# A change to a kernel

A Trainium2 kernel in raw Bass. Each change is traced through the code before it is run; then its result is given, and at the end why.

## The inputs

From the reference program:

~~~python
kernel_name = 'mk_adaln_d2_jaxref_r8_8c9f8e'
~~~

The reference program's inputs, by name, type and shape:

~~~text
L0_attn_x: float32 [8, 512, 128]
L0_attn_Wc_down: float32 [128, 64]
L0_attn_Wq_up: float32 [64, 128]
L0_attn_Wkv_up: float32 [64, 16]
L0_attn_Wc_proj: float32 [128, 128]
L0_ffn_Wr: float32 [128, 8]
L0_ffn_W1: float32 [8, 128, 512]
L0_ffn_b1: float32 [8, 512]
L0_ffn_W2: float32 [8, 512, 128]
L0_ffn_b2: float32 [8, 128]
L0_c: float32 [8, 128]
L0_wmod: float32 [128, 768]
L1_attn_W_qkv: float32 [128, 384]
L1_attn_ln_gamma: float32 [8]
L1_attn_ln_beta: float32 [8]
L1_attn_W_proj: float32 [128, 128]
L1_attn_b_proj: float32 [128]
L1_ffn_W_r: float32 [128, 128]
L1_ffn_W_k: float32 [128, 128]
L1_ffn_W_v: float32 [128, 128]
L1_ffn_mu_r: float32 [128]
L1_ffn_mu_k: float32 [128]
L1_c: float32 [8, 128]
L1_wmod: float32 [128, 768]
~~~

## The kernel

This version passes the check below. Parts that the changes do not touch are left out, as marked.

~~~python
from contextlib import ExitStack
import concourse.bass as bass
from concourse import mybir
F32 = mybir.dt.float32
BF16 = mybir.dt.bfloat16
I32 = mybir.dt.int32
ALU = mybir.AluOpType
ACT = mybir.ActivationFunctionType
AX_X = mybir.AxisListType.X
P = 128
NB, T, D = 8, 512, 128
NT = T // P
NTILE = NB * NT
NH, DH = 16, 8
LAT = 64
NE, DI = 8, 512
CAP = 1024
NC_DI = DI // P
NS = CAP // P
ROW = D + NE
EPS = 1e-5
# ... lines 22 to 32 left out
NCH = 6
# ... lines 34 to 40 left out
NGRP = len(GROUPS)
HEAD_STEPS, BODY_STEPS = 1, 8
SLOTS = 4
def spread_groups():
# ... lines 45 to 47 left out
    acc = 0
# ... lines 49 to 87 left out
def program(nc, ctx, ins, out):
    def sb(name, shape, dt=F32):
        return ctx.enter_context(nc.sbuf_tensor(name, shape, dt))
# ... lines 91 to 99 left out
        return nc.dram_tensor(name, shape, dt, kind="Internal").ap()
# ... lines 101 to 112 left out
    X = sb("X", [P, NTILE, D])
# ... lines 114 to 118 left out
    modT = sb("modT", [P, 2, NCH, NB])
# ... lines 120 to 123 left out
    WT = sb("WT", [P, 3, D])
    GG = sb("GG", [P, NB, D])
    WPG = sb("WPG", [P, NB, D])
    WVG = sb("WVG", [P, NB, D])
    BPG = sb("BPG", [P, NB, D])
    m1 = sb("m1", [P, 2])
# ... lines 130 to 134 left out
    mu = sb("mu", [P, 2])
# ... lines 136 to 161 left out
    xn = sb0("xn", [P, NT, D])
    hT = sb0("hT", [P, T])
# ... lines 164 to 180 left out
    mv2 = sb0("mv2", [P, NT, 2])
    ve2 = sb0("ve2", [P, NT])
    rs2 = sb0("rs2", [P, NT])
    xn2 = sb0("xn2", [P, NT, D])
# ... lines 185 to 203 left out
    S = {n: sem("a0_" + n) for n in names}
# ... lines 205 to 233 left out
    def link(eng, s, ins):
        chains[id(s)] = chains.get(id(s), 0) + 1
        ins.then_inc(s, 1)
        eng.wait_ge(s, chains[id(s)])
    def barrier(eng, k):
        eng.drain().then_inc(s_phase, 1)
        eng.wait_ge(s_phase, 5 * k)
    def bc(ap, shape):
        return ap.to_broadcast(shape)
    def tensor_part(pe):
# ... lines 244 to 305 left out
        def maxima(n, groups):
            for o, k in groups:
# ... lines 308 to 311 left out
                G = NGRP * b + k
# ... lines 313 to 315 left out
                if G >= 2:
                    pe.wait_ge(S["red_done"], G - 1)
# ... lines 318 to 323 left out
        def misc(kind, b):
# ... lines 325 to 332 left out
            elif kind == "k":
                pe.wait_ge(S["misc_free"], M0.full(("hT", b)))
# ... lines 335 to 428 left out
    def scalar_part(act):
        act.wait_ge(s_w, 16 * len(first_weights))
        nc.scalar.activation(sT_e[:, :, :], cT[:, :, :], ACT.Exp, scale=-1.0).then_inc(s_mod_e, 1)
        act.wait_ge(s_downT, 1)
        nc.scalar.activation(downT[:, :], bank[0][0:LAT, 0:P], ACT.Copy).then_inc(s_downT_cp, 1)
        act.wait_ge(s_fold, 1)
        nc.scalar.activation(w_fold[:, :], bank[1][:, 0:D + 2 * DH], ACT.Copy).then_inc(s_fold_cp, 1)
        def full(u):
            act.wait_ge(S["misc_full"], M0.full(u))
        def misc(kind, b):
            m = ps_misc
            if kind == "hT":
# ... lines 441 to 443 left out
                nc.scalar.activation(hT[:, :], m[:, :], ACT.Identity, bias=modT[:, 0, 0, b:b + 1],
                                     scale=modT[:, 0, 1, b:b + 1]).then_inc(S["misc_free"], 1)
            elif kind == "q":
# ... lines 447 to 449 left out
                nc.scalar.activation(qs[:, 0, :], m[:, :], ACT.Copy).then_inc(S["q1_rdy"], 1)
            elif kind == "k":
# ... lines 452 to 454 left out
                nc.scalar.activation(ks[:, 0, :], m[:, 0:P], ACT.Copy).then_inc(S["k1_rdy"], 1)
            elif kind == "h2" and b < LB - 2:
# ... lines 457 to 459 left out
                nc.scalar.activation(h2T[:, :], m[:, :], ACT.Copy).then_inc(S["misc_free"], 1)
        def y_out(Y):
# ... lines 462 to 467 left out
            nc.scalar.activation(ysb[Y % 2][:, :], ps_y[:, :], ACT.Copy).then_inc(S["y_ev"], 1)
        for n in range(-LEAD, NB + TAIL):
            for s in range(NSTEP):
                t = NSTEP * n + s
                if 0 <= n < NB:
                    for half in range(2):
                        act.wait_ge(S["sT_full"], 2 * t + half + 1)
                        if t >= 2:
                            act.wait_ge(S["pv_done"], t - 1)
                        nc.scalar.activation(PR[t % 2][:, 2 * half:2 * half + 2, :],
                                             ps_s[half][:, :].rearrange("p (a f) -> p a f", a=2), ACT.Exp,
                                             scale=DH ** -0.5).then_inc(S["exp_done"], 1)
# ... lines 480 to 490 left out
        for (lo, hi), done in zip(TILES, (10, 15)):
# ... lines 492 to 494 left out
    def vector_part(dve):
        def lk(ins):
            link(dve, s_dve, ins)
# ... lines 498 to 509 left out
        def modulation_columns():
            dve.wait_ge(s_modps, 1)
            lk(nc.vector.tensor_copy(modT[:, 0, 0:2, :].rearrange("p c b -> p (c b)"), ps_y[:, 0:2 * NB]))
            nc.vector.tensor_scalar_add(modT[:, 0, 1, :], modT[:, 0, 1, :], 1.0).then_inc(s_modT, 1)
# ... lines 514 to 613 left out
        def last_rows(g, bank_, done):
# ... lines 615 to 618 left out
            nc.vector.tensor_tensor(yrows[:, g, :].rearrange("p (j l d) -> p l j d", j=4, l=4), v4[:, :, :, 0:DH],
                                    bc(r4.unsqueeze(3), [P, 4, 4, DH]), ALU.mult).then_inc(tl_dve, 1)
# ... lines 621 to 652 left out
        for n in range(-LEAD, NB + TAIL):
            for s in range(NSTEP):
                for o, k in CHUNKS[s]:
                    b = n + o
                    if 0 <= b < NB:
                        g, hs = GROUPS[k]
                        G = NGRP * b + k
                        w = P * (g + 1)
                        dve.wait_ge(S["mx_full"], G + 1)
# ... lines 662 to 664 left out
                        nc.vector.tensor_reduce(MX[b % 2][:, c:c + len(hs)],
                                                ps_mx[G % 2][:, 0:len(hs) * w].rearrange("p (x w) -> p x w", w=w),
                                                AX_X, ALU.max).then_inc(S["red_done"], 1)
# ... lines 668 to 674 left out
                if 0 <= b < LB - 1 and s == 0:
                    dve.wait_ge(S["misc_free"], M0.full(("pj", b)))
# ... lines 677 to 694 left out
                if n == LB and s == 6:
                    b = LB - 1
                    dve.wait_ge(S["misc_free"], M0.full(("pj", b)))
# ... lines 698 to 734 left out
    def gpsimd_part(pool):
        def lk(ins):
            link(pool, s_pool, ins)
        lk(nc.gpsimd.memset(ident[:, :], 0.0))
        lk(nc.gpsimd.affine_select(out=ident[:, :], in_=ident[:, :], compare_op=ALU.not_equal, fill=1.0, base=0,
                                   pattern=[[-1, P]], channel_multiplier=1))
        lk(nc.gpsimd.memset(identb[:, :], 0.0))
        lk(nc.gpsimd.affine_select(out=identb[:, :], in_=identb[:, :], compare_op=ALU.not_equal, fill=1.0, base=0,
                                   pattern=[[-1, P]], channel_multiplier=1))
        lk(nc.gpsimd.memset(maskT[:, :], 0.0))
        lk(nc.gpsimd.affine_select(out=maskT[:, :], in_=maskT[:, :], compare_op=ALU.is_ge, fill=-BIG, base=0,
                                   pattern=[[-1, P]], channel_multiplier=1))
# ... lines 747 to 778 left out
        for n in range(-LEAD, NB + TAIL):
            for s in range(NSTEP):
                b = n + 2
                if 0 <= b < NB and s == 0:
# ... lines 783 to 785 left out
                    if b >= 1:
                        pool.wait_ge(S["misc_full"], M0.full(("hT", b - 1)))
# ... lines 788 to 821 left out
                if 0 <= b < LB and s == 6:
                    pool.wait_ge(DS["yt_in"], 16 * (b + 1))
                    pool.wait_ge(DS["rl_in"], 16 * (b + 1))
                    if b >= 1:
                        pool.wait_ge(S["misc_full"], M0.full(("pj", b - 1)))
# ... lines 827 to 829 left out
        def last_rstd(lo, hi):
            lk(nc.gpsimd.tensor_scalar(ve2[:, lo:hi], mv2[:, lo:hi, 1], EPS, None, ALU.add))
            nc.gpsimd.tensor_tensor(rs2[:, lo:hi], ve2[:, lo:hi], neghalf[:, lo:hi], ALU.pow).then_inc(tl_rs, 1)
        pool.wait_ge(S["mv2_rdy"], LB)
        last_rstd(0, NT)
        for (lo, hi), done in zip(TILES, (5, 11)):
# ... lines 836 to 838 left out
    def sync_part(sp):
# ... lines 840 to 859 left out
        for n in range(-LEAD, NB + TAIL):
            for s in range(NSTEP):
# ... lines 862 to 879 left out
                if 0 <= b < LB and s == 4:
# ... lines 881 to 886 left out
                    sp.dma_start(rl[:, :], bass.AP(r.tensor, 0, [[T, NH], [0, DH], [1, T]])).then_inc(DS["rl_in"], 16)
# ... lines 888 to 940 left out
                if 0 <= n < NB and s == 9:
                    for dst, src in late_weights[n::NB]:
                        sp.dma_start(dst, src, allow_slow_non_contiguous=True).then_inc(s_lw, 16)
                    if n == 0:
                        sp.dma_start(d_acc.rearrange("(i p) d -> p i d", p=P),
                                     bc(zrow[:, :].unsqueeze(1), [P, NTILE, D])).then_inc(s_lw, 16)
# ... lines 947 to 966 left out
    g.modT = modT
# ... lines 968 to 976 left out
    g.mu = mu
# ... lines 978 to 988 left out
    g.WT, g.GG, g.WPG, g.WVG, g.BPG, g.m1, g.gmean = WT, GG, WPG, WVG, BPG, m1, gmean
# ... lines 990 to 1013 left out
def moe(nc, ctx, g):
    ph = ExitStack()
    def sb(name, shape, dt=F32):
        return ph.enter_context(nc.sbuf_tensor(name, shape, dt))
    def sem(name):
        return ctx.enter_context(nc.semaphore(name))
    def bc(ap, shape):
        return ap.to_broadcast(shape)
    NG = P // NE
    NR = NE - 1
    ITS = (0, 0, 0, 1, 2, 3, 4, 5, 6, 7, 0)
# ... lines 1025 to 1058 left out
    A = sb("A", [P, NE, NTILE, 2 * NS], BF16)
# ... lines 1060 to 1099 left out
    def link(eng, s, ins):
        g.chains[id(s)] = g.chains.get(id(s), 0) + 1
        ins.then_inc(s, 1)
        eng.wait_ge(s, g.chains[id(s)])
    def gpsimd_part(pool):
        def lk(ins):
            link(pool, s_pool, ins)
        pool.wait_ge(b2_in, 16)
        pool.wait_ge(gb_cp, 1)
        nc.gpsimd.tensor_tensor(b2g[:, :], gbT[:, :], bc(b2T[:, 0:1], [P, NB]), ALU.mult).then_inc(b2g_rdy, 1)
# ... lines 1110 to 1138 left out
    def vector_part(dve):
        def lk(ins):
            link(dve, s_dve, ins)
        V = nc.vector
# ... lines 1143 to 1151 left out
        with dve.Fori(0, DIGITS // UNROLL) as q:
            for x in range(UNROLL):
# ... lines 1154 to 1167 left out
                V.tensor_tensor(cand[:, :], nxt[:, :], bc(take[:, 0:1], [P, 3]), ALU.bitwise_or).then_inc(rnd, 1)
# ... lines 1169 to 1171 left out
        V.tensor_copy(thb[:, :], bc(thr[:, :].bitcast(F32), [P, P])).then_inc(r_sel, 1)
# ... lines 1173 to 1175 left out
        V.tensor_tensor(gt[:, :, :], g.SC[:, :, :], bc(TH[:, :].unsqueeze(2), full3), ALU.is_gt).then_inc(r_sel, 1)
        V.tensor_tensor(eq[:, :, :], g.SC[:, :, :], bc(TH[:, :].unsqueeze(2), full3), ALU.is_equal).then_inc(r_sel, 1)
# ... lines 1178 to 1205 left out
        def onehot(rx):
# ... lines 1207 to 1209 left out
            V.tensor_tensor(R[rx % 2][:, :, :], bc(ps_r[:, 0:P].unsqueeze(1), [P, NTILE, P]),
                            bc(slotf[:, rx + 1, :].unsqueeze(2), [P, NTILE, P]), ALU.is_equal).then_inc(R_rdy, 1)
# ... lines 1212 to 1234 left out
        for it in range(LOOP, len(ITS)):
# ... lines 1236 to 1257 left out
            V.scalar_tensor_tensor(g.WVG[:, j, :], gate[2], 0.5, g.WT[:, 2, :], ALU.mult, ALU.mult).then_inc(gg_cp, 1)
# ... lines 1259 to 1262 left out
    def tensor_part(pe):
        T_ = nc.tensor
# ... lines 1265 to 1268 left out
        T_.transpose(ps_l[:, 0:NB], g.modR[:, 0, 5 * D:6 * D], g.ident[0:NB, 0:NB]).then_inc(gb_ps, 1)
# ... lines 1270 to 1342 left out
        for r in range(DIGITS):
# ... lines 1344 to 1347 left out
            T_.matmul(ps_r[:, 0:3], group, cnt[:, :], start=True, stop=True).then_inc(sum_rdy, 1)
        pe.wait_ge(r_sel, THR_ROWS)
        T_.transpose(ps_r[:, P:2 * P], thb[:, :], g.ident[:, :]).then_inc(r_ps, 1)
        flat = lambda t: t[:, :, :].rearrange("p e t -> p (e t)")
        pe.wait_ge(r_sel, IS_ABOVE)
        T_.matmul(ps_r[:, 256:512], ones[:, :], flat(gt), start=True, stop=True).then_inc(r_ps, 1)
# ... lines 1354 to 1356 left out
        T_.matmul(ps_l[:, 256:512], ones[:, :], flat(eq), start=True, stop=True).then_inc(r_ps, 1)
# ... lines 1358 to 1362 left out
        T_.matmul(ps_r[:, P:P + 1], upper, ones[:, 0:1], start=True, stop=True).then_inc(r_ps, 1)
        pe.wait_ge(r_sel, SELECTED)
        T_.matmul(ps_x[1][:, 0:256], upm, flat(sel), start=True, stop=True)
        T_.matmul(ps_x[1][:, 256:512], ones[:, :], flat(sel), start=True, stop=True).then_inc(r_ps, 1)
# ... lines 1367 to 1404 left out
    def scalar_part(act):
        act.wait_ge(gb_ps, 1)
        nc.scalar.activation(gbT[:, :], ps_l[:, 0:NB], ACT.Copy).then_inc(gb_cp, 1)
        def rows_copy(rx, h):
# ... lines 1409 to 1411 left out
            nc.scalar.activation(XT[rx % 2][:, 512 * h:512 * h + 512], ps_x[h][:, :], ACT.Copy).then_inc(x_cp, 1)
        def gelu(it, h):
            if it >= 1:
                act.wait_ge(o_ps, 2 * it - 1 + h)
            for c in range(NC_DI):
                u = NC_DI * (2 * it + h) + c
                act.wait_ge(h_ps, u + 1)
                nc.scalar.activation(H[h][:, c, :], ps_h[u % 2][:, :], ACT.Gelu,
                                     bias=g.b1T[:, ITS[it], c:c + 1]).then_inc(h_cp, 1)
        def out_copy(it, h):
            e = ITS[it]
            act.wait_ge(o_ps, 2 * it + h + 1)
            if e:
                if e >= 2:
                    act.wait_ge(oT_ps, 2 * (e - 2) + h + 1)
                nc.scalar.activation(OT[h][:, :], ps_o[h][:, :], ACT.Identity, bias=b2T[:, e:e + 1]).then_inc(o_cp, 1)
            else:
                c = CHUNK_OF[it]
                b = 2 * c + h
                nc.scalar.activation(YD[:, CAP * c + 512 * h:CAP * c + 512 * h + 512], ps_o[h][:, :], ACT.Identity,
                                     bias=b2g[:, b:b + 1], scale=gbT[:, b:b + 1]).then_inc(o_cp, 1)
        act.wait_ge(b2g_rdy, 1)
        for it in range(len(ITS)):
# ... lines 1435 to 1441 left out
            if it == LOOP - 1:
                act.wait_ge(wT_ps, 1)
                nc.scalar.activation(g.WT[:, :, :], ps_l[:, 0:3 * D].rearrange("p (k d) -> p k d", d=D), ACT.Copy
# ... lines 1445 to 1462 left out
NU = 2 * NT
HU = NH // 2
DV = DH + 1
SB = 3
LAG = 2
RSQRT_MAGIC = float(0x5F3759DF)
# ... lines 1469 to 1495 stand in the diff
def parts(kind):
    for x, r in TILES_OF.items():
        if kind[len(kind) - 1:] == x and x:
            return kind[:len(kind) - 1], x, r[0], r[1]
    return kind, "", 0, NT
SLOTS1 = range(-NU * LEAD1, NU * (NB + TAIL1))
AT1 = {U: [] for U in SLOTS1}
for _kind in MISC_ORDER:
    for _x in TILES_OF:
# ... lines 1505 to 1507 left out
def at1(kind, U):
    return [b for b in range(NB) if step1(kind, b) == U]
def late1(kind, U):
    return [(b, x) for b in range(NB) for x in TILES_OF if step1(kind + x, b) == U]
DVE_HEADS, ACT_HEADS = (0, 1, 2, 3, 4), (5, 6, 7)
def block1(nc, ctx, g, out):
    ph = ExitStack()
    def sb(name, shape, dt=F32):
        return ph.enter_context(nc.sbuf_tensor(name, shape, dt))
    def sem(name):
        return ctx.enter_context(nc.semaphore(name))
    def bc(ap, shape):
        return ap.to_broadcast(shape)
    X, modT, ident = g.X, g.modT, g.ident
    wqk = g.w_qkv[:, 0:2 * D]
    GG, WPG, WVG, BPG, WT, m1 = g.GG, g.WPG, g.WVG, g.BPG, g.WT, g.m1
# ... lines 1524 to 1527 left out
    t1 = sb("t1", [P, 2, T])
    xm = sb("xm", [P, 2, T])
    head = sb("head", [P, NH])
# ... lines 1531 to 1533 left out
    yrow = [sb(f"yrow{i}", [P, 2 * P]) for i in range(2)]
    mv = [g.bmv, sb("bmv1", [P, NT, 2])]
    ve = [g.bve, sb("bve1", [P, NT])]
    rs = [g.brs, sb("brs1", [P, NT])]
    xn = [sb(f"bxn{i}", [P, NT, D]) for i in range(2)]
# ... lines 1539 to 1548 stand in the diff
    PB = [sb(f"PB{i}", [P, 512]) for i in range(3)]
    PT = [sb(f"PT{i}", [P, 512]) for i in range(2)]
    rcp = sb("rcp", [P, 2, NH])
    YN = sb("YN", [P, NT, D])
    yT = sb("yT", [P, T])
    stat2 = sb("bstat2", [P, NT, 6])
    mv2 = sb("bmv2", [P, NT, 2])
# ... lines 1556 to 1562 stand in the diff
    OU = sb("OU", [P, NT, D])
    ps = [ph.enter_context(nc.psum_tensor(f"b1ps{i}", [P, 512], F32)) for i in range(8)]
# ... lines 1565 to 1571 stand in the diff
    first_keys, head_rdy = sem("b1_first_keys"), sem("b1_head_mask")
    acc_in, o_st = [sem(f"b1_acc_in{i}") for i in range(2)], sem("b1_out_stored")
    s_dve, s_pool = g.s_dve, g.s_pool
    M = Misc([x for U in SLOTS1 for x in AT1[U]], 3)
    def link(eng, s, ins):
        g.chains[id(s)] = g.chains.get(id(s), 0) + 1
        ins.then_inc(s, 1)
        eng.wait_ge(s, g.chains[id(s)])
    def keys_loaded(b):
        return 16 * NH * (b // 2 + b % 2)
# ... lines 1582 to 1585 left out
    def full(eng, u):
        eng.wait_ge(S[f"misc_full{M.bank(u)}"], M.full(u))
    def free(u):
        return S[f"misc_free{M.bank(u)}"]
    def evacuated(eng, u):
        eng.wait_ge(free(u), M.full(u))
    def rows(b, lo=0, hi=NT):
        return X[:, NT * b + lo:NT * b + hi, :]
    def turn(b, x):
        return b + 1 + (x == "B")
    def norm_stats(lk, src, st, m_, rdy, n=NT):
        V = nc.vector
        for i in range(n):
            last = V.bn_stats(st[:, i, :], src[:, i, :])
        lk(last)
# ... lines 1601 to 1608 stand in the diff
            lk(eng.tensor_scalar(w_, w_, -0.5, 1.5, ALU.mult, ALU.add))
            last = eng.tensor_tensor(y_, y_, w_, ALU.mult)
            if step < 2:
                lk(last)
        last.then_inc(S["rq"], 1)
    def first_rows(dve):
        V = nc.vector
        def lk(ins):
            link(dve, s_dve, ins)
        dve.wait_ge(acc_in[0], 16)
        lk(V.tensor_tensor(AC[0][:, :, :], AC[0][:, :, :], bc(GG[:, 0:1, :], [P, NT, D]), ALU.mult))
        lk(V.tensor_tensor(rows(0), rows(0), AC[0][:, :, :], ALU.add))
        norm_stats(lk, rows(0), stat, mv[0], S["mv"])
    def first_root(pool):
        G = nc.gpsimd
        pool.wait_ge(S["mv"], 1)
        link(pool, s_pool, G.tensor_scalar(ve[0][:, :], mv[0][:, :, 1], EPS, None, ALU.add))
        G.tensor_tensor(rs[0][:, :], ve[0][:, :], g.neghalf[:, :], ALU.pow).then_inc(S["rs"], 1)
# ... lines 1627 to 1633 left out
    def tensor_part(pe):
        T_ = nc.tensor
        def misc(kind, b):
# ... lines 1637 to 1639 left out
            c0, c1 = P * lo, P * hi
            if M.full(u) >= 2:
                pe.wait_ge(free(u), M.full(u) - 1)
            if kind == "hT":
                pe.wait_ge(S["xn"], b + 1)
                for i in range(NT):
                    last = T_.transpose(m[:, P * i:P * i + P], xn[b % 2][:, i, :], ident[:, :])
            elif kind[:2] == "qk":
                i = int(kind[2])
                evacuated(pe, ("hT", b))
                T_.matmul(m[:, 0:2 * D], hT[:, P * i:P * i + P], wqk, start=True, stop=True)
                for w in range(2):
                    for h2 in range(2):
                        last = T_.matmul(m[64 * h2:64 * h2 + 64, 2 * D + 64 * w:2 * D + 64 * w + 64],
                                         hT[:, P * i + 64 * w:P * i + 64 * w + 64],
                                         g.w_qkv[:, 2 * D:3 * D].rearrange("c (a b d) -> c b a d", b=2, d=DH)[:, h2],
                                         start=True, stop=True, tile_position=(0, 64 * h2), skip_group_check=True)
            elif kind == "kT" or kind == "qT":
                pe.wait_ge(S["qkn"], b + 1)
                o = D if kind == "kT" else 0
                for i in range(NT):
                    last = T_.transpose(m[:, P * i:P * i + P], QKN[:, i, o:o + D], ident[:, :])
            elif kind[0] == "n":
                tile = NT * b + int(kind[1])
                pe.wait_ge(S["yrow"], tile + 1)
                for hh in range(2):
                    last = T_.transpose(m[:, P * hh:P * hh + P], yrow[tile % 2][:, P * hh:P * hh + P], ident[:, :])
            elif kind == "yT":
                evacuated(pe, (f"n{hi - 1}", b))
                for i in range(lo, hi):
                    last = T_.transpose(m[:, P * i:P * i + P], YN[:, i, :], ident[:, :])
            elif kind == "pj":
                evacuated(pe, ("yT" + x, b))
                for i in range(lo, hi):
                    last = T_.matmul(m[:, P * i:P * i + P], yT[:, P * i:P * i + P], WPG[:, b, :], start=True, stop=True)
            elif kind == "gT":
                pe.wait_ge(S["xn2"], turn(b, x))
# ... lines 1677 to 1687 stand in the diff
                    last = T_.matmul(m[:, P * i:P * i + P], KA2[:, P * i:P * i + P], WVG[:, b, :], start=True, stop=True)
            last.then_inc(S[f"misc_full{M.bank(u)}"], 1)
        def scores(U):
            b, u = divmod(U, NU)
            i = u // 2
            if u == 0:
                evacuated(pe, ("qT", b))
# ... lines 1695 to 1700 left out
            for j in range(4):
                q = P * i + 32 * j
                o = P * i + 64 * (j // 2)
                for hh in range(2):
                    last = T_.matmul(ps_s[(U + hh) % SB][32 * j:32 * j + 32, :], QT[b % 2][64 * hh:64 * hh + 64, q:q + 32],
# ... lines 1706 to 1730 left out
        for U in SLOTS1:
# ... lines 1732 to 1739 left out
    def scalar_part(act):
        A_ = nc.scalar
        A_.activation(KB[1][:, :, :].rearrange("p h (a d) -> p (h a) d", d=D), bc(g.zrow[:, :].unsqueeze(1), [P, HU * T // D, D]),
                      ACT.Copy).then_inc(S["kz"], 1)
        def misc(kind, b):
# ... lines 1745 to 1747 left out
            c0, c1 = P * lo, P * hi
            if kind == "hT":
                full(act, u)
                A_.activation(hT[:, :], m[:, :], ACT.Identity, bias=modT[:, 1, 0, b:b + 1],
                              scale=modT[:, 1, 1, b:b + 1]).then_inc(free(u), 1)
            elif kind[:2] == "qk":
# ... lines 1754 to 1756 left out
                if t >= 2:
                    act.wait_ge(S["var"], t - 1)
                A_.activation(sq[t % 2][:, :], m[:, 0:2 * D], ACT.Square).then_inc(S["sq"], 1)
                if i == 0 and b >= 2:
                    act.wait_ge(S["qkn"], b - 1)
                A_.activation(QK[b % 2][:, i, :], m[:, 0:2 * D], ACT.Copy).then_inc(S["qk_cp"], 1)
                if b >= 3:
                    act.wait_ge(S["v_ps"], NU * (b - 3) + 2 * i + 2)
# ... lines 1765 to 1767 left out
                A_.activation(VB[b % 3][0:64, i, :, :, 0:DH], mv4[0:64], ACT.Copy)
                A_.activation(VB[b % 3][64:P, i, :, :, DV:DV + DH], mv4[64:P], ACT.Copy).then_inc(free(u), 1)
            elif kind == "kT":
# ... lines 1771 to 1775 left out
                A_.activation(KT[:, :], m[:, :], ACT.Identity, bias=g.beta[:, 0:1], scale=g.gamma[:, 0:1]
                              ).then_inc(free(u), 1)
                if b == 0:
                    evacuated(act, u)
                    act.wait_ge(head_rdy, 1)
                    for a in ACT_HEADS:
                        last = A_.activation(KB[0][:, a, :], KT[:, :], ACT.Copy, scale=pair[:, a:a + 1])
                    last.then_inc(first_keys, 1)
            elif kind == "qT":
                full(act, u)
                if b >= 2:
                    act.wait_ge(S["s_ps"], NU * (b - 1))
                A_.activation(QT[b % 2][:, :], m[:, :], ACT.Identity, bias=g.beta[:, 0:1], scale=g.gamma[:, 0:1]
                              ).then_inc(free(u), 1)
            elif kind == "yT":
                full(act, u)
# ... lines 1792 to 1804 stand in the diff
                    act.wait_ge(S["ka2"], turn(b, x) - 1)
                A_.activation(KA[:, c0:c1], m[:, c0:c1], ACT.Relu).then_inc(free(u), 1)
            elif kind == "cr":
                full(act, u)
                if b >= 1 and x != "B":
                    evacuated(act, ("kv", b - 1))
                A_.activation(RT[:, c0:c1], m[:, c0:c1], ACT.Tanh, scale=0.5).then_inc(free(u), 1)
        for U in SLOTS1:
            W = U - LAG
            if U % 2 == 0 and 0 <= W - 1 < NU * NB:
# ... lines 1815 to 1818 left out
                A_.activation(yrow[tile % 2][:, :], ps_v[:, 0:2 * P], ACT.Copy).then_inc(S["yrow"], 1)
            if 0 <= W < NU * NB:
                act.wait_ge(S["t_ps"], W + 1)
                if W >= 2:
                    act.wait_ge(S["v_ps"], W - 1)
                A_.activation(PT[W % 2][:, :], ps_t[:, :], ACT.Copy).then_inc(S["pt"], 1)
            if 0 <= U < NU * NB:
                act.wait_ge(S["sub"], U + 1)
# ... lines 1827 to 1832 stand in the diff
        V = nc.vector
        def lk(ins):
            link(dve, s_dve, ins)
        def apply_norm(b):
            dve.wait_ge(S["rs"], b + 1)
            for i in range(NT):
                last = V.tensor_scalar(xn[b][:, i, :], X[:, NT * b + i, :], mv[b][:, i, 0:1], rs[b][:, i:i + 1],
                                       ALU.subtract, ALU.mult)
            last.then_inc(S["xn"], 1)
        def clear_values(i):
            lk(V.memset(VF[i][:, :], 0.0))
            V.memset(VB[i][0:64, :, :, :, DH:DV], 1.0)
            V.memset(VB[i][64:P, :, :, :, DV + DH:2 * DV], 1.0).then_inc(S["vz"], 1)
# ... lines 1846 to 1854 stand in the diff
            u = rows_of(tile)
            full(dve, u)
            v4 = m_of(u)[:, 0:2 * P].rearrange("p (a c) -> p a c", c=32)[:, :, 0:2 * DV].rearrange("p a (b x) -> p a b x", x=DV)
            lk(V.reciprocal(rcp[:, tile % 2, :].rearrange("p (a b) -> p a b", b=2), v4[:, :, :, DH]))
            if i == 0 and tile >= NT:
                full(dve, ("yT", tile // NT - 1))
            V.tensor_tensor(YN[:, i, :].rearrange("p (a b d) -> p a b d", b=2, d=DH), v4[:, :, :, 0:DH],
# ... lines 1862 to 1868 stand in the diff
        clear_values(1)
        apply_norm(1)
        clear_values(2)
        for U in SLOTS1:
            if 0 <= U < NU * NB:
                dve.wait_ge(S["s_ps"], U + 1)
                s3 = ps_s[U % SB][:, :].rearrange("p (h s) -> p h s", h=HU)
                lk(V.tensor_reduce(mxs[U % 2][:, :], s3, AX_X, ALU.max))
                if U >= 3:
                    dve.wait_ge(S["exp"], U - 2)
                V.tensor_tensor(SU[U % 3][:, :].rearrange("p (h s) -> p h s", h=HU), s3,
                                bc(mxs[U % 2][:, :].unsqueeze(2), [P, HU, 512 // HU]),
# ... lines 1881 to 1887 left out
            for b in at1("kT", U):
                if b == 0:
                    evacuated(dve, ("kT", 0))
                    dve.wait_ge(head_rdy, 1)
                    for a in DVE_HEADS:
                        last = V.tensor_scalar(KB[0][:, a, :], KT[:, :], pair[:, a:a + 1], None, ALU.mult)
# ... lines 1894 to 1923 stand in the diff
                u = ("kv" + x, b)
                full(dve, u)
                evacuated(dve, ("cr" + x, b))
                if b >= 1 and x != "B":
                    dve.wait_ge(S["xo"], b)
                V.scalar_tensor_tensor(OU[:, lo:hi, :].rearrange("p i d -> p (i d)"), RT[:, c0:c1], 1.0, m_of(u)[:, c0:c1],
                                       ALU.add, ALU.mult).then_inc(free(u), 1)
                if x:
                    evacuated(dve, u)
                    V.tensor_tensor(rows(b, lo, hi), rows(b, lo, hi), OU[:, lo:hi, :], ALU.add).then_inc(S["xo"], 1)
            for b, x in late1("pj", U):
                lo, hi = TILES_OF[x]
                c0, c1 = P * lo, P * hi
                u = ("pj" + x, b)
                full(dve, u)
                dve.wait_ge(S["bp"], b + 1)
                V.tensor_tensor(rows(b, lo, hi), rows(b, lo, hi), m_of(u)[:, c0:c1].rearrange("p (i d) -> p i d", i=hi - lo),
                                ALU.add).then_inc(free(u), 1)
                evacuated(dve, u)
                if b >= 1 and x != "B":
# ... lines 1944 to 1953 stand in the diff
                                               ALU.subtract, ALU.mult)
                    last.then_inc(S["xn2"], 1)
            for b in at1("qkn", U):
                dve.wait_ge(S["rq"], b + 1)
                dve.wait_ge(S["qk_cp"], NT * (b + 1))
                if b >= 1:
                    full(dve, ("kT", b - 1))
# ... lines 1961 to 1967 stand in the diff
        def lk(ins):
            link(pool, s_pool, ins)
        def norm_apply(dst, src, m_, r_, rdy):
            for i in range(NT):
                last = G.tensor_scalar(dst[:, i, :], src[:, i, :], m_[:, i, 0:1], r_[:, i:i + 1],
                                       ALU.subtract, ALU.mult)
            last.then_inc(rdy, 1)
        def rstd(ve_, m_, dst):
            lk(G.tensor_scalar(ve_[:, :], m_[:, :, 1], EPS, None, ALU.add))
            lk(G.tensor_tensor(dst[:, :], ve_[:, :], g.neghalf[:, :], ALU.pow))
        def add_acc(b):
            a = AC[b % 2]
            pool.wait_ge(acc_in[b % 2], 16 * (b // 2 + 1))
            lk(G.tensor_tensor(a[:, :, :], a[:, :, :], bc(GG[:, b:b + 1, :], [P, NT, D]), ALU.mult))
            G.tensor_tensor(rows(b), rows(b), a[:, :, :], ALU.add).then_inc(S["xadd"], 1)
        add_acc(1)
        lk(G.memset(head[:, :], 1.0))
        lk(G.affine_select(out=head[:, :], in_=head[:, :], compare_op=ALU.is_ge, fill=0.0, base=0,
                           pattern=[[-DH, NH]], channel_multiplier=1))
        lk(G.affine_select(out=head[:, :], in_=head[:, :], compare_op=ALU.is_ge, fill=0.0, base=DH - 1,
                           pattern=[[DH, NH]], channel_multiplier=-1))
        G.tensor_tensor(pair[:, :], head[:, 0:HU], head[:, HU:NH], ALU.add).then_inc(head_rdy, 1)
        pool.wait_ge(S["mv"], 2)
        lk(G.tensor_scalar(ve[1][:, :], mv[1][:, :, 1], EPS, None, ALU.add))
        G.tensor_tensor(rs[1][:, :], ve[1][:, :], g.neghalf[:, :], ALU.pow).then_inc(S["rs"], 1)
        for U in SLOTS1:
            for b in at1("acc", U):
                if b >= 2:
                    add_acc(b)
            for b in [b for b, x in late1("xo", U) if not x]:
                evacuated(pool, ("kv", b))
                G.tensor_tensor(rows(b), rows(b), OU[:, :, :], ALU.add).then_inc(S["xo"], 1)
            for b in at1("bias", U):
                pool.wait_ge(S["xn"], b + 1)
                G.tensor_tensor(rows(b), rows(b), bc(BPG[:, b:b + 1, :], [P, NT, D]), ALU.add).then_inc(S["bp"], 1)
            for b in at1("xn", U):
                if b >= 2:
                    pool.wait_ge(S["mv"], b + 1)
                    rstd(ve[b % 2], mv[b % 2], rs[b % 2])
                    full(pool, ("hT", b - 2))
                    norm_apply(xn[b % 2], rows(b), mv[b % 2], rs[b % 2], S["xn"])
# ... lines 2009 to 2015 stand in the diff
                if b >= 1 and x != "B":
                    full(pool, ("kv", b - 1))
# ... lines 2018 to 2024 stand in the diff
                    continue
                rstd(ve2, mv2, rs2)
                if b >= 1:
                    full(pool, ("gT", b - 1))
                norm_apply(xn2, rows(b), mv2, rs2, S["xn2"])
    def sync_part(sp):
        ov = out.rearrange("b (i p) d -> b p i d", p=P)
        for U in SLOTS1:
            for b in at1("acc", U + 1):
# ... lines 2034 to 2036 left out
            for b in at1("kT", U):
                if b >= 1:
                    evacuated(sp, ("kT", b))
                    if b == 1:
                        sp.wait_ge(S["kz"], 1)
                    if b >= 2:
                        sp.wait_ge(S["s_ps"], NU * (b - 1))
                    for h in range(NH):
                        sp.dma_start(KB[b % 2][DH * h:DH * h + DH, h % HU, :], KT[DH * h:DH * h + DH, :]
                                     ).then_inc(k_in[b % 2], 16)
            for b, x in late1("xo", U):
                lo, hi = TILES_OF[x]
                sp.wait_ge(S["xo"], turn(b, x))
# ... lines 2050 to 2071 left out
~~~

## The check

Each version is built for the chip and then run in the instruction-level simulator with its race detector on. The run must end, and the outputs must be finite and agree with the reference within bounds. A version can fail by a data race, a semaphore race, a deadlock, NaN or inf, wrong values, a read of memory that it has not written, or a refusal by the build. The simulator fills memory that was never written with NaN and refuses most reads of bytes that still belong to an earlier tile.

## Change 1, to the kernel above

~~~diff
--- before.py
+++ after.py
@@ -1469,27 +1469,27 @@
 STEP1 = {"acc": (-3, 0), "stats": (-3, 2), "xn": (-3, 3), "hT": (-3, 6), "qk0": (-3, 7), "qk1": (-2, 0), "qk2": (-2, 1),
          "qk3": (-2, 2), "bias": (-2, 1), "rq0": (-2, 3), "newton": (-2, 4), "qkn": (-2, 7), "kT": (-1, 1), "qT": (-1, 2),
          "n0": (0, 5), "n1": (0, 7), "n2": (1, 1), "n3": (1, 3), "yT": (1, 4), "pj": (1, 6), "xn2": (1, 7),
-         "gT": (2, 3), "xm": (2, 4), "ck": (2, 5), "ka2": (2, 6), "cr": (2, 6), "kv": (3, 0), "xo": (3, 1)}
+         "gT": (2, 3), "xk": (2, 4), "xr": (2, 5), "ck": (2, 6), "ka2": (2, 7), "cr": (2, 7), "kv": (3, 0), "xo": (3, 1)}
+LAST = NB - 1
+END = NU * LAST
 FIRST1 = {("qkn", 1): 2, ("kT", 1): 3, ("qT", 1): 4,
-          ("hT", 2): 1, ("qk0", 2): 2, ("qk1", 2): 3, ("qk2", 2): 4, ("qk3", 2): 5, ("rq0", 2): 6, ("newton", 2): 7,
-          ("qkn", 2): 10, ("kT", 2): 11, ("qT", 2): 12,
-          ("stats", 3): 4, ("xn", 3): 5, ("hT", 3): 8, ("qk0", 3): 9, ("qk1", 3): 10, ("qk2", 3): 11, ("qk3", 3): 12,
-          ("rq0", 3): 13, ("newton", 3): 14, ("qkn", 3): 17, ("kT", 3): 18, ("qT", 3): 19,
-          ("bias", 0): 5, ("bias", 1): 6, ("bias", 2): 8, ("bias", 3): 9}
-LAST = NB - 1
-FIRST1.update({("kv", LAST - 2): NU * LAST + 7, ("xo", LAST - 2): NU * LAST + 7,
-               ("pj", LAST - 1): NU * LAST + 5, ("xn2", LAST - 1): NU * LAST + 5, ("gT", LAST - 1): NU * LAST + 7,
-               ("xm", LAST - 1): NU * LAST + 8, ("ck", LAST - 1): NU * LAST + 9, ("ka2", LAST - 1): NU * LAST + 9,
-               ("cr", LAST - 1): NU * LAST + 9, ("kv", LAST - 1): NU * LAST + 10, ("xo", LAST - 1): NU * LAST + 11})
+          ("acc", 2): -16, ("stats", 2): -15, ("xn", 2): -14, ("hT", 2): 0, ("qk0", 2): 1, ("qk1", 2): 2, ("qk2", 2): 3, ("qk3", 2): 4,
+          ("rq0", 2): 5, ("newton", 2): 5, ("qkn", 2): 8,
+          ("stats", 3): 4, ("xn", 3): 4, ("hT", 3): 7, ("qk0", 3): 8, ("qk1", 3): 9, ("qk2", 3): 10, ("qk3", 3): 11,
+          ("rq0", 3): 12, ("bias", 0): 7, ("bias", 1): 10, ("bias", 2): 15, ("bias", 3): 22,
+          ("pj", LAST - 1): END + 5, ("xn2", LAST - 1): END + 6, ("gT", LAST - 1): END + 8, ("ck", LAST - 1): END + 10,
+          ("ka2", LAST - 1): END + 13, ("cr", LAST - 1): END + 14, ("kv", LAST - 1): END + 16, ("xo", LAST - 1): END + 17}
 TILES_OF = {"": (0, NT), "A": (0, 2), "B": (2, NT)}
-LATE = ["yT", "pj", "xn2", "gT", "xm", "ck", "ka2", "cr", "kv", "xo"]
-LATE_AT = {"A": (8, 9, 10, 11, 12, 13, 14, 14, 15, 16), "B": (12, 13, 14, 15, 16, 17, 18, 18, 19, 20)}
-PART_AT = {(kind + x, LAST): NU * LAST + u for x in LATE_AT for kind, u in zip(LATE, LATE_AT[x])}
+LATE = ["yT", "pj", "xn2", "gT", "ck", "ka2", "cr", "kv", "xo"]
+LATE_AT = {"A": (8, 9, 12, 15, 17, 18, 19, 21, 21), "B": (12, 13, 15, 18, 20, 21, 22, 23, 23)}
+PART_AT = {(kind + x, LAST): END + u for x in LATE_AT for kind, u in zip(LATE, LATE_AT[x])}
 MISC_ORDER = ["kT", "qT", "qk0", "qk1", "qk2", "qk3", "gT", "ck", "yT", "n0", "n1", "n2", "n3", "kv", "cr", "pj", "hT"]
+def mixed_late(b):
+    return b >= LAST - 1
 def step1(kind, b):
     if (kind, b) in PART_AT:
         return PART_AT[kind, b]
-    if kind not in STEP1 or (b == LAST and kind in LATE):
+    if kind not in STEP1 or (b == LAST and kind in LATE) or (kind in ("xk", "xr") and mixed_late(b)):
         return None
     n, u = STEP1[kind]
     return FIRST1.get((kind, b), NU * (b + n) + u)
@@ -1539,10 +1539,10 @@
     hT = sb("bhT", [P, T])
     sq = [sb(f"sq{i}", [P, 2 * D]) for i in range(2)]
     QK = [sb(f"QK{i}", [P, NT, 2 * D]) for i in range(2)]
-    var = sb("var", [P, NT, 2 * NH])
+    var = [sb(f"var{i}", [P, NT, 2 * NH]) for i in range(2)]
     nwt = sb("nwt", [P, NT, 2 * NH])
     half = sb("half", [P, NT, 2 * NH], I32)
-    rq = sb("rq", [P, NT, 2 * NH])
+    rq = [sb(f"rq{i}", [P, NT, 2 * NH]) for i in range(2)]
     QKN = sb("QKN", [P, NT, 2 * D])
     mxs = [sb(f"mxs{i}", [P, HU]) for i in range(2)]
     SU = [sb(f"SU{i}", [P, 512]) for i in range(3)]
@@ -1556,7 +1556,8 @@
     ve2 = sb("bve2", [P, NT])
     rs2 = sb("brs2", [P, NT])
     xn2 = sb("bxn2", [P, NT, D])
-    GT = sb("GT", [P, T + 1])
+    GT = [sb(f"GT{i}", [P, T + 1]) for i in range(2)]
+    WM = sb("WM", [P, 2, 2, D])
     KA = sb("KA", [P, T])
     KA2 = sb("KA2", [P, T])
     RT = sb("RT", [P, T])
@@ -1565,7 +1566,7 @@
     ps_s, ps_t, ps_v, ps_m = ps[0:SB], ps[SB], ps[SB + 1], ps[SB + 2:8]
     names = ["yrow", "kz", "vz", "s_ps", "sub", "exp", "t_ps", "pt", "v_ps",
              "xadd", "mv", "rs", "xn", "qk_cp", "sq", "var", "rq0", "rq", "qkn", "bp",
-             "mv2", "rs2", "xn2", "t1", "xm", "ka2", "xo", "misc_free0", "misc_free1", "misc_free2",
+             "mv2", "rs2", "xn2", "t1", "xk", "xr", "gz", "wm", "ka2", "xo", "misc_free0", "misc_free1", "misc_free2",
              "misc_full0", "misc_full1", "misc_full2"]
     S = {n: sem("b1_" + n) for n in names}
     k_in = [sem(f"b1_keys_in{i}") for i in range(2)]
@@ -1601,8 +1602,8 @@
         for i in range(n):
             last = V.bn_aggr(m_[:, i, :], st[:, i, :])
         last.then_inc(rdy, 1)
-    def newton(eng, lk):
-        v_, y_, w_ = var[:, :, :], rq[:, :, :], nwt[:, :, :]
+    def newton(eng, lk, b):
+        v_, y_, w_ = var[b % 2][:, :, :], rq[b % 2][:, :, :], nwt[:, :, :]
         for step in range(3):
             lk(eng.tensor_tensor(w_, v_, y_, ALU.mult))
             lk(eng.tensor_tensor(w_, w_, y_, ALU.mult))
@@ -1677,11 +1678,25 @@
                 for i in range(lo, hi):
                     last = T_.transpose(m[:, P * i:P * i + P], xn2[:, i, :], ident[:, :])
             elif kind == "ck":
-                pe.wait_ge(S["xm"], turn(b, x))
-                last = T_.matmul(m[:, c0:c1], WT[:, 1, :], xm[:, 1, c0:c1], start=True, stop=True)
+                if mixed_late(b):
+                    evacuated(pe, ("gT" + x, b))
+                    pe.wait_ge(S["wm"], 1)
+                    for w in range(2):
+                        last = T_.matmul(m[:, c0:c1], WM[:, 1, w, :], GT[b % 2][:, c0 + 1 - w:c1 + 1 - w],
+                                         start=(w == 0), stop=(w == 1))
+                else:
+                    pe.wait_ge(S["xk"], b + 1)
+                    last = T_.matmul(m[:, :], WT[:, 1, :], xm[:, 1, :], start=True, stop=True)
             elif kind == "cr":
+                if not mixed_late(b):
+                    pe.wait_ge(S["xr"], b + 1)
                 for i in range(lo, hi):
-                    last = T_.matmul(m[:, P * i:P * i + P], xm[:, 0, P * i:P * i + P], WT[:, 0, :], start=True, stop=True)
+                    if mixed_late(b):
+                        for w in range(2):
+                            last = T_.matmul(m[:, P * i:P * i + P], GT[b % 2][:, P * i + 1 - w:P * i + P + 1 - w], WM[:, 0, w, :],
+                                             start=(w == 0), stop=(w == 1))
+                    else:
+                        last = T_.matmul(m[:, P * i:P * i + P], xm[:, 0, P * i:P * i + P], WT[:, 0, :], start=True, stop=True)
             elif kind == "kv":
                 pe.wait_ge(S["ka2"], turn(b, x))
                 for i in range(lo, hi):
@@ -1792,13 +1807,15 @@
                 A_.activation(yT[:, c0:c1], m[:, c0:c1], ACT.Copy).then_inc(free(u), 1)
             elif kind == "gT":
                 full(act, u)
-                if b >= 1:
-                    act.wait_ge(S["xm"], turn(b, x) - 1)
-                A_.activation(GT[:, 1 + c0:1 + c1], m[:, c0:c1], ACT.Identity, bias=modT[:, 1, 3, b:b + 1],
+                if b < 2:
+                    act.wait_ge(S["gz"], 1)
+                else:
+                    act.wait_ge(S["xr"], b - 1)
+                A_.activation(GT[b % 2][:, 1 + c0:1 + c1], m[:, c0:c1], ACT.Identity, bias=modT[:, 1, 3, b:b + 1],
                               scale=modT[:, 1, 4, b:b + 1]).then_inc(free(u), 1)
-                evacuated(act, u)
-                A_.activation(t1[:, 0, c0:c1], GT[:, 1 + c0:1 + c1], ACT.Copy, scale=g.mu[:, 0:1])
-                A_.activation(t1[:, 1, c0:c1], GT[:, 1 + c0:1 + c1], ACT.Copy, scale=g.mu[:, 1:2]).then_inc(S["t1"], 1)
+                if not mixed_late(b):
+                    evacuated(act, u)
+                    A_.activation(t1[:, 1, :], GT[b % 2][:, 1:T + 1], ACT.Copy, scale=g.mu[:, 1:2]).then_inc(S["t1"], 1)
             elif kind == "ck":
                 full(act, u)
                 if b >= 1:
@@ -1827,6 +1844,10 @@
                 if U >= 3:
                     act.wait_ge(S["t_ps"], U - 2)
                 A_.activation(PB[U % 3][:, :], SU[U % 3][:, :], ACT.Exp).then_inc(S["exp"], 1)
+            for b in at1("xk", U):
+                if b >= 1:
+                    act.wait_ge(S["xr"], b)
+                A_.activation(t1[:, 0, :], GT[b % 2][:, 1:T + 1], ACT.Copy, scale=g.mu[:, 0:1]).then_inc(S["t1"], 1)
             for kind, b in AT1[U]:
                 misc(kind, b)
     def vector_part(dve):
@@ -1846,9 +1867,9 @@
         def squares_sum(i, b):
             t = NT * b + i
             dve.wait_ge(S["sq"], t + 1)
-            if i == 0 and b >= 1:
-                dve.wait_ge(S["rq"], b)
-            V.tensor_reduce(var[:, i, :], sq[t % 2][:, :].rearrange("p (h d) -> p h d", d=DH), AX_X,
+            if i == 0 and b >= 2:
+                dve.wait_ge(S["rq"], b - 1)
+            V.tensor_reduce(var[b % 2][:, i, :], sq[t % 2][:, :].rearrange("p (h d) -> p h d", d=DH), AX_X,
                             ALU.add).then_inc(S["var"], 1)
         def normalise_rows(tile):
             i = tile % NT
@@ -1862,7 +1883,12 @@
                             bc(rcp[:, tile % 2, :].rearrange("p (a b) -> p a b", b=2).unsqueeze(3), [P, HU, 2, DH]),
                             ALU.mult).then_inc(free(u), 1)
         apply_norm(0)
-        V.memset(GT[:, 0:1], 0.0)
+        V.memset(GT[0][:, 0:1], 0.0)
+        V.memset(GT[1][:, 0:1], 0.0).then_inc(S["gz"], 1)
+        for k in range(2):
+            V.tensor_scalar(WM[:, k, 0, :], WT[:, k, :], g.mu[:, k:k + 1], None, ALU.mult)
+            last = V.tensor_scalar(WM[:, k, 1, :], WT[:, k, :], m1[:, k:k + 1], None, ALU.mult)
+        last.then_inc(S["wm"], 1)
         clear_values(0)
         dve.wait_ge(S["xadd"], 1)
         norm_stats(lk, rows(1), stat, mv[1], S["mv"])
@@ -1894,30 +1920,33 @@
                     last.then_inc(first_keys, 1)
             for b in at1("rq0", U):
                 dve.wait_ge(S["var"], NT * (b + 1))
-                lk(V.tensor_scalar(var[:, :, :], var[:, :, :], 1.0 / DH, EPS, ALU.mult, ALU.add))
-                lk(V.tensor_scalar(half[:, :, :], var[:, :, :].bitcast(I32), 1, None, ALU.logical_shift_right))
-                if b >= 1:
-                    dve.wait_ge(S["qkn"], b)
-                V.tensor_scalar(rq[:, :, :].bitcast(I32), half[:, :, :], -1.0, RSQRT_MAGIC, ALU.mult,
+                v_ = var[b % 2][:, :, :]
+                lk(V.tensor_scalar(v_, v_, 1.0 / DH, EPS, ALU.mult, ALU.add))
+                lk(V.tensor_scalar(half[:, :, :], v_.bitcast(I32), 1, None, ALU.logical_shift_right))
+                if b >= 2:
+                    dve.wait_ge(S["qkn"], b - 1)
+                V.tensor_scalar(rq[b % 2][:, :, :].bitcast(I32), half[:, :, :], -1.0, RSQRT_MAGIC, ALU.mult,
                                 ALU.add).then_inc(S["rq0"], 1)
                 if b == 0:
                     dve.wait_ge(S["rq0"], 1)
-                    newton(V, lk)
+                    newton(V, lk, b)
             for b in at1("stats", U):
                 if b >= 2:
                     dve.wait_ge(S["xadd"], b)
                     dve.wait_ge(S["xn"], b - 1)
                     norm_stats(lk, rows(b), stat, mv[b % 2], S["mv"])
-            for b, x in late1("xm", U):
-                lo, hi = TILES_OF[x]
-                c0, c1 = P * lo, P * hi
-                dve.wait_ge(S["t1"], turn(b, x))
-                if b >= 1 and x != "B":
+            for b in at1("xk", U):
+                dve.wait_ge(S["t1"], 2 * b + 1)
+                if b >= 1:
                     full(dve, ("ck", b - 1))
+                V.scalar_tensor_tensor(xm[:, 1, :], GT[b % 2][:, 0:T], m1[:, 1:2], t1[:, 1, :], ALU.mult, ALU.add
+                                       ).then_inc(S["xk"], 1)
+            for b in at1("xr", U):
+                dve.wait_ge(S["t1"], 2 * b + 2)
+                if b >= 1:
                     full(dve, ("cr", b - 1))
-                V.scalar_tensor_tensor(xm[:, 1, c0:c1], GT[:, c0:c1], m1[:, 1:2], t1[:, 1, c0:c1], ALU.mult, ALU.add)
-                V.scalar_tensor_tensor(xm[:, 0, c0:c1], GT[:, c0:c1], m1[:, 0:1], t1[:, 0, c0:c1], ALU.mult,
-                                       ALU.add).then_inc(S["xm"], 1)
+                V.scalar_tensor_tensor(xm[:, 0, :], GT[b % 2][:, 0:T], m1[:, 0:1], t1[:, 0, :], ALU.mult, ALU.add
+                                       ).then_inc(S["xr"], 1)
             for b, x in late1("kv", U):
                 lo, hi = TILES_OF[x]
                 c0, c1 = P * lo, P * hi
@@ -1944,10 +1973,10 @@
                     dve.wait_ge(S["xn2"], b)
                 norm_stats(lk, rows(b, lo, hi), stat2[:, lo:hi, :], mv2[:, lo:hi, :], S["mv2"], hi - lo)
             for b, x in late1("xn2", U):
-                if x:
+                if mixed_late(b):
                     lo, hi = TILES_OF[x]
-                    dve.wait_ge(S["rs2"], 1 + (x == "B"))
-                    if x == "A":
+                    dve.wait_ge(S["rs2"], turn(b, x) - LAST + 1)
+                    if x != "B":
                         full(dve, ("gT", b - 1))
                     for i in range(lo, hi):
                         last = V.tensor_scalar(xn2[:, i, :], X[:, NT * b + i, :], mv2[:, i, 0:1], rs2[:, i:i + 1],
@@ -1961,7 +1990,7 @@
                     full(dve, ("qT", b - 1))
                 V.tensor_tensor(QKN[:, :, :].rearrange("p i (h d) -> p (i h) d", d=DH),
                                 QK[b % 2][:, :, :].rearrange("p i (h d) -> p (i h) d", d=DH),
-                                bc(rq[:, :, :].rearrange("p i h -> p (i h)").unsqueeze(2),
+                                bc(rq[b % 2][:, :, :].rearrange("p i h -> p (i h)").unsqueeze(2),
                                    [P, NT * 2 * NH, DH]), ALU.mult).then_inc(S["qkn"], 1)
     def gpsimd_part(pool):
         G = nc.gpsimd
@@ -2009,7 +2038,7 @@
             for b in at1("newton", U):
                 if b >= 1:
                     pool.wait_ge(S["rq0"], b + 1)
-                    newton(G, lk)
+                    newton(G, lk, b)
             for b, x in late1("ka2", U):
                 c0, c1 = P * TILES_OF[x][0], P * TILES_OF[x][1]
                 evacuated(pool, ("ck" + x, b))
@@ -2018,7 +2047,9 @@
                 G.tensor_tensor(KA2[:, c0:c1], KA[:, c0:c1], KA[:, c0:c1], ALU.mult).then_inc(S["ka2"], 1)
             for b, x in late1("xn2", U):
                 pool.wait_ge(S["mv2"], turn(b, x))
-                if x:
+                if mixed_late(b):
+                    if b == LAST:
+                        pool.wait_ge(S["xn2"], LAST)
                     lo, hi = TILES_OF[x]
                     lk(G.tensor_scalar(ve2[:, lo:hi], mv2[:, lo:hi, 1], EPS, None, ALU.add))
                     G.tensor_tensor(rs2[:, lo:hi], ve2[:, lo:hi], g.neghalf[:, lo:hi], ALU.pow).then_inc(S["rs2"], 1)
~~~

### Trace

1. Hunks in order.
- Schedule: `xm` splits into `xk` (2,4) and `xr` (2,5); `ck`, `ka2`, `cr` move; `FIRST1`, `LATE_AT` are renumbered; `mixed_late(b)` covers b = 6, 7; END = 56.
- Buffers: `var`, `rq`, `GT` become pairs; `WM` [P,2,2,128] is new; semaphores `xk`, `xr`, `gz`, `wm` are new.
- `newton` takes b.
- PE: `ck`/`cr` for b = 6, 7 use `WM` and shifted `GT`, two accumulating matmuls.
- ACT: `gT` writes `GT[b % 2]`; the `t1[:, 0]` copy moves to `xk`.
- DVE: `squares_sum`, `rq0`, `xk`, `xr`, `xn2`, `qkn`, and preamble memsets and `WM`.
- Pool: `newton`, and `xn2` for b = 6 yields only `rs2`.

2. Slot range. The last xo is END+23 = 79. The old one was END+20 = 76 and `SLOTS1` ends at a multiple of 8, so it reaches at least 80. The new last slot fits. Sync's early load is `at1("acc", U + 1)` at U = -17; old `qk1` 0 already sits at slot -16, so that slot is used. The body of that load is left out.

3. Front of the schedule. Slots for b = 2: add_acc -16, stats -15, xn -14, hT 0, qk 1..4, rq0 and newton 5, qkn 8, kT 9, qT 10.
- Pool at -14 waits `mv` 3 and `full(pool, ("hT", 0))`; hT 0 is at -18. Closed.
- Could Pool's `xn` increment to 3 overtake DVE's `apply_norm(1)`? DVE stats 2 comes after that call and VectorE is strict FIFO by the Trainium skill's TensorE page, so `mv` 3 follows it. Closed.
- `mv[0]` is rewritten after `dve.wait_ge(S["xn"], b - 1)` = 1. `xn[0]` is rewritten after hT 0 is full.
- newton 2 shares slot 5 with rq0 2: Pool waits `rq0` 3, DVE waits `var` 12, whose squares come from qk3 at slot 4. No cycle.

4. b = 3: stats and xn 4, hT 7, qk 8..11, rq0 and newton 12, qkn 15 by default, kT 17, qT 18. In slot 4 Pool waits DVE's `mv` 4 and DVE waits `xadd` 3 from slot 0. ACT's `VB` wait at qk3 is `v_ps` 8, pv of W = 7; at slot 10 ACT already copies `ps_v` for W - 1 = 7, so PE issues it by then. Closed.

5. Bias order. Slots: b = 0 at 7, 1 at 10, 2 at 15, 3 at 22, while bias 4 defaults to 8·2+1 = 17. So the fourth `bp` increment belongs to bias 4, and `dve.wait_ge(S["bp"], b + 1)` = 4 for pj 3 no longer proves bias 3. Is bias 3 ordered before pj 3 (slot 38) otherwise? Pool adds acc 6 at slot 24, after bias 3; DVE's stats 6 at slot 26 waits `xadd` 6. Both additions sit on one Pool queue, and each core serves the same partitions of both; the skill describes that queue as strict FIFO per core, and an instruction completes when all eight are done. The `xadd` increment of that later add therefore follows bias 3, and newton 5 (slot 28) with qkn 5's `rq` 6 (slot 31) gives a second chain. pj 4 waits `bp` 5, which includes both. The count is misaligned but harmless.

6. `var`/`rq` pairs. Squares for b ≥ 2 wait `rq` ≥ b-1, so newton b-2 has finished with `var[b % 2]`. `rq0` waits `qkn` ≥ b-1, so the reader of `rq[b % 2]` is done. `half` is consumed on DVE; `nwt` passes from DVE's newton 0 to Pool's newton 1 through `rq0` 2, and DVE links between. Every reader names `[b % 2]`. Closed.

7. `GT`/`t1` for b = 0..5. ACT order: gT b (t1 = 2b+1), xk b (2b+2). DVE waits exactly these.
- `GT[b % 2]` is rewritten after `xr` ≥ b-1, so DVE's xk and xr of b-2 are done.
- `t1[:, 1]` at gT b: the printed wait covers only xr b-2; is xk b-1 finished reading? PE's ck b-1 waits `xk` ≥ b, and ACT waited on that ck's full at slot 8(b+1)+6, before gT b. Closed by `full(act, u)` in `ck`.
- `t1[:, 0]` is rewritten after `xr` ≥ b, meaning xr b-1 is done. `xm` halves wait full of ck, cr b-1. PE ck waits `xk` b+1; cr waits `xr` b+1.

8. b = 6, 7 on PE. `WM[:, k, 0]` is WT·mu with `GT` columns c0+1..c1, and `WM[:, k, 1]` is WT·m1 with c0..c1-1: algebraically the old mix, with channel on partitions on both sides. At most column 512 is read of 513. Each pair is start then accumulate on the same columns; the next i's start clears bits only after the previous pair is complete, and data stays. `cr` has no `GT` wait of its own, but ck precedes it on PE (66 before 70; 73 before 75; 76 before 78) with `evacuated(pe, ("gT" + x, b))`. Part B's column 256 comes from gT A, earlier on ACT. Column 0 is the memset, which ACT awaited by `gz` before gT 0. gT 6 waits `xr` 5, gT 7 `xr` 6, and the total is 6. `pe.wait_ge(S["wm"], 1)` covers `WM`.

9. Who writes the inputs of `WM`? The preceding part's DVE reads `g.WT[:, 2, :]` for `WVG`, and WT is one ACT copy of all three; the wait line is left out. `mu` comes from the first part, `m1` from the preceding part's DVE. The operands are fp32 [P,1] scalars with SBUF in and out, legal on VectorE.

10. `xn2` hand-over. Pool `rs2` counts 1 (b 6), 2 (7A), 3 (7B); DVE waits turn-7+1 = 1, 2, 3. `xn2` reaches 6 from Pool, then 7 from DVE; DVE's pj 6 already waited `xn2` 6, so increments are ordered. Pool waits `xn2` 7 before rewriting `rs2` for b = 7. `mv2` rewriting at pj 7A waits `xn2` 7. DVE writes `xn2` after full of gT 5, then gT 6. In slot 62 DVE waits Pool, which waits `mv2` 7 from DVE slot 61: no cycle.

11. Tail cycles. PE order: pj6 61, ck5 62, cr5 63, gT6, yTA, kv5 64, pjA 65, ck6 66, yTB 68, pjB 69, cr6 70, gTA 71, kv6 72, ckA 73, gTB 74, crA 75, ckB 76, kvA 77, crB 78, kvB 79, with n rows at 61, 63, 65, 67. ka2 runs at 63, 69, 74, 77, each after its ck and before its kv. ACT's waits `ka2` 7 and 8 at ckA, ckB come from 69 and 74; cr 6 needs kv 5, crA needs kv 6. DVE kvA waits `xo` 7, Pool slot 73. Three rotating banks free only on earlier slots. No wait points forward.

12. Space grows by 1024 + 2052 + 2048 bytes per partition and three semaphores; neither total can be formed.

13. Weighing: the riskiest spot is bias 3 behind bias 4, closed by `dve.wait_ge(S["xadd"], b)` at stats 6; next is `t1[:, 1]`, closed through ck's full. No certain fault remains; the residual risk is unseen budgets and left-out lines. The forecast is a pass.

Verdict before the run: it passes the check (chance of passing: 82 in 100).

### Result

The version passed the check. It also gave the right result on a Trainium2 chip.

## Why change 1 passed

A near version deadlocked:

~~~text
DeadlockException: Deadlock detected!
simulate(): machine quiescent with 19 timeline(s) still parked — deadlock:
  core 0 I-11130: parked on SemWait { wait: SyncWait { sync_type: semaphore, id: 219, ant_name: Some("b1_mv"), wait_mode: sem_ge_imm, wait_value: Some(3), wait_reg: None }, receive_overhead_ns: 35 }
  core 0 I-12038: parked on SemWait { wait: SyncWait { sync_type: semaphore, id: 239, ant_name: Some("b1_misc_free0"), wait_mode: sem_ge_imm, wait_value: Some(6), wait_reg: None }, receive_overhead_ns: 0 }
[cut]
~~~

From that version to this one:

~~~diff
--- before.py
+++ after.py
@@ -1474,5 +1474,5 @@
 END = NU * LAST
 FIRST1 = {("qkn", 1): 2, ("kT", 1): 3, ("qT", 1): 4,
-          ("stats", 2): -15, ("xn", 2): -14, ("hT", 2): 0, ("qk0", 2): 1, ("qk1", 2): 2, ("qk2", 2): 3, ("qk3", 2): 4,
+          ("acc", 2): -16, ("stats", 2): -15, ("xn", 2): -14, ("hT", 2): 0, ("qk0", 2): 1, ("qk1", 2): 2, ("qk2", 2): 3, ("qk3", 2): 4,
           ("rq0", 2): 5, ("newton", 2): 5, ("qkn", 2): 8,
           ("stats", 3): 4, ("xn", 3): 4, ("hT", 3): 7, ("qk0", 3): 8, ("qk1", 3): 9, ("qk2", 3): 10, ("qk3", 3): 11,
~~~

Stats for b = 2 moved early, so the accumulator add it depends on had to move too. On DVE, `dve.wait_ge(S["xadd"], b)` needs `xadd` 2. `add_acc(1)` gives 1 and `add_acc(2)` gives 2, both on Pool. Pool also runs `pool.wait_ge(S["mv"], b + 1)`, here `mv` 3, before normalising b = 2. DVE raises `mv` 3 only after those stats.

The line that keeps this right is `("acc", 2): -16`: Pool adds at -16, DVE takes stats at -15, Pool waits at -14. The near version lacks that entry, so acc 2 falls to its default, 8·(2 − 3) + 0 = -8. Pool then stops at -14 on `mv` 3, before the add at -8 that DVE needs, and the wait closes on itself. The message shows this: I-11130 is parked on `b1_mv` at 3, very likely Pool's wait. The wait of I-12038 on `b1_misc_free0` at 6 is likely downstream; the message does not name the pair.

Before the change the defaults kept the order: acc -8, stats -6, xn -5. The rule, that a queue's earlier wait must not need its own later instruction, comes from the code and the message.

The trace in hindsight. The forecast was right.

Step 3 decided it with "add_acc -16, stats -15, xn -14", the right order. It quoted neither the `xadd` 2 wait nor the default of -8, so the cycle was listed around rather than tested. Step 13 called bias 3 the riskiest spot; that order holds on recount (bias 4 at 17, bias 3 at 22, pj 3 at 38), but the near version broke at acc 2.

Step 2's "so that slot is used" rests on the unprinted `LEAD1` and load body. Step 11's "Three rotating banks free only on earlier slots" was not counted bank by bank. Step 9 leaned on a left-out wait, and step 12 left open totals that cannot be formed. The pass settles these doubts for this version.

To carry over. When a slot table moves a consumer earlier, compute the slot, defaults included, of every producer it waits for. Then check that the producer's own queue does not meet, before it, a wait on that consumer's result.
